# A change to a kernel

A Trainium2 kernel in raw Bass. Each change is traced through the code before it is run; then its result is given, and at the end why.

## The reference

~~~python
import numpy as np
import jax
import jax.numpy as jnp
def _softmax(x, axis=-1):
    return jax.nn.softmax(x, axis=axis)
def _gelu(x):
    return jax.nn.gelu(x, approximate=True)
def _silu(x):
    return jax.nn.silu(x)
def _sigmoid(x):
    return jax.nn.sigmoid(x)
def _layernorm(x, axis=-1, eps=1e-05):
    m = jnp.mean(x, axis=axis, keepdims=True)
    v = jnp.var(x, axis=axis, keepdims=True)
    return (x - m) / jnp.sqrt(v + eps)
def _scatter_add(tgt, idx, src, axis=0):
    return tgt.at[idx].add(src)
def _segment_sum(src, seg, n):
    return jax.ops.segment_sum(src, seg, n)
kernel_name = 'mk_macaron_d1_jaxref_r8_15e8fd'
def setup_inputs(seed: int=0):
    np.random.seed(seed)
    _w = jnp.asarray
    def _L0_attn_setup():
        import jax, jax.numpy as jnp
        import numpy as np
        D_MODEL = 128
        N_HEADS = 16
        WINDOW = 32
        SEQ = 512
        BATCH = 1
        NEG_INF = -1e+30
        key = jax.random.key(seed)
        ks = jax.random.split(key, 5)
        scale = 0.02
        inp = {'x': jax.random.normal(ks[0], (BATCH, SEQ, D_MODEL), jnp.float32)}
        for i, name in enumerate(['Wq', 'Wk', 'Wv', 'Wo']):
            inp[name] = jax.random.normal(ks[1 + i], (D_MODEL, D_MODEL), jnp.float32) * scale
        for name in ['bq', 'bk', 'bv', 'bo']:
            inp[name] = jnp.zeros((D_MODEL,), jnp.float32)
        return inp
    _L0_attn_in = _L0_attn_setup()
    def _L0_ffn_setup():
        import jax, jax.numpy as jnp
        import numpy as np
        D_MODEL = 128
        D_FF = 512
        NUM_EXPERTS = 8
        key = jax.random.key(seed)
        ks = jax.random.split(key, 8)
        scale_in = 1.0 / np.sqrt(D_MODEL)
        scale_ff = 1.0 / np.sqrt(D_FF)
        x = jax.random.normal(ks[0], (4, 256, D_MODEL), dtype=jnp.float32)
        gate_w = jax.random.uniform(ks[1], (NUM_EXPERTS, D_MODEL), jnp.float32, -scale_in, scale_in)
        gate_b = jax.random.uniform(ks[2], (NUM_EXPERTS,), jnp.float32, -scale_in, scale_in)
        expert_bias = jnp.zeros((NUM_EXPERTS,), dtype=jnp.float32)
        w1 = jax.random.uniform(ks[3], (NUM_EXPERTS, D_MODEL, D_FF), jnp.float32, -scale_in, scale_in)
        b1 = jax.random.uniform(ks[4], (NUM_EXPERTS, D_FF), jnp.float32, -scale_in, scale_in)
        w2 = jax.random.uniform(ks[5], (NUM_EXPERTS, D_FF, D_MODEL), jnp.float32, -scale_ff, scale_ff)
        b2 = jax.random.uniform(ks[6], (NUM_EXPERTS, D_MODEL), jnp.float32, -scale_ff, scale_ff)
        return {'x': x, 'gate_w': gate_w, 'gate_b': gate_b, 'expert_bias': expert_bias, 'w1': w1, 'b1': b1, 'w2': w2, 'b2': b2}
    _L0_ffn_in = _L0_ffn_setup()
    _d = {'L0_attn_x': _L0_attn_in['x'], 'L0_attn_Wq': _L0_attn_in['Wq'], 'L0_attn_bq': _L0_attn_in['bq'], 'L0_attn_Wk': _L0_attn_in['Wk'], 'L0_attn_bk': _L0_attn_in['bk'], 'L0_attn_Wv': _L0_attn_in['Wv'], 'L0_attn_bv': _L0_attn_in['bv'], 'L0_attn_Wo': _L0_attn_in['Wo'], 'L0_attn_bo': _L0_attn_in['bo'], 'L0_ffn_gate_w': _L0_ffn_in['gate_w'], 'L0_ffn_gate_b': _L0_ffn_in['gate_b'], 'L0_ffn_expert_bias': _L0_ffn_in['expert_bias'], 'L0_ffn_w1': _L0_ffn_in['w1'], 'L0_ffn_b1': _L0_ffn_in['b1'], 'L0_ffn_w2': _L0_ffn_in['w2'], 'L0_ffn_b2': _L0_ffn_in['b2']}
    _x0 = _d['L0_attn_x']
    _d['L0_attn_x'] = jax.random.normal(jax.random.fold_in(jax.random.key(seed), 1), (16, 256, 128), dtype=_x0.dtype)
    del _x0
    return _d
def reference(L0_attn_x, L0_attn_Wq, L0_attn_bq, L0_attn_Wk, L0_attn_bk, L0_attn_Wv, L0_attn_bv, L0_attn_Wo, L0_attn_bo, L0_ffn_gate_w, L0_ffn_gate_b, L0_ffn_expert_bias, L0_ffn_w1, L0_ffn_b1, L0_ffn_w2, L0_ffn_b2):
    def _L0_attn_ref(x, Wq, bq, Wk, bk, Wv, bv, Wo, bo):
        import jax, jax.numpy as jnp
        import numpy as np
        D_MODEL = 128
        N_HEADS = 16
        WINDOW = 32
        SEQ = 512
        BATCH = 1
        NEG_INF = -1e+30
        B, S, D = x.shape
        H = N_HEADS
        hd = D // H
        q = (x @ Wq + bq).reshape(B, S, H, hd).transpose(0, 2, 1, 3)
        k = (x @ Wk + bk).reshape(B, S, H, hd).transpose(0, 2, 1, 3)
        v = (x @ Wv + bv).reshape(B, S, H, hd).transpose(0, 2, 1, 3)
        scale = 1.0 / jnp.sqrt(jnp.asarray(hd, x.dtype))
        scores = jnp.einsum('bhqd,bhkd->bhqk', q, k) * scale
        i = jnp.arange(S)[:, None]
        j = jnp.arange(S)[None, :]
        allowed = (j <= i) & (i - j < WINDOW)
        scores = jnp.where(allowed, scores, NEG_INF)
        attn = jax.nn.softmax(scores, axis=-1)
        out = jnp.einsum('bhqk,bhkd->bhqd', attn, v)
        out = out.transpose(0, 2, 1, 3).reshape(B, S, D)
        return out @ Wo + bo
    def _L0_ffn_ref(x, gate_w, gate_b, expert_bias, w1, b1, w2, b2):
        import jax, jax.numpy as jnp
        import numpy as np
        D_MODEL = 128
        D_FF = 512
        NUM_EXPERTS = 8
        gate_logits = jnp.einsum('bsd,ed->bse', x, gate_w) + gate_b + expert_bias
        top_idx = jnp.argmax(gate_logits, axis=-1)
        out = jnp.zeros_like(x)
        for e in range(NUM_EXPERTS):
            mask = (top_idx == e)[..., None].astype(x.dtype)
            h = jax.nn.relu(jnp.einsum('bsd,df->bsf', x, w1[e]) + b1[e])
            y = jnp.einsum('bsf,fd->bsd', h, w2[e]) + b2[e]
            out = out + mask * y
        return out
    x = L0_attn_x
    x = x + 0.5 * _L0_ffn_ref(_layernorm(x, axis=-1), L0_ffn_gate_w, L0_ffn_gate_b, L0_ffn_expert_bias, L0_ffn_w1, L0_ffn_b1, L0_ffn_w2, L0_ffn_b2)
    x = x + _L0_attn_ref(_layernorm(x, axis=-1), L0_attn_Wq, L0_attn_bq, L0_attn_Wk, L0_attn_bk, L0_attn_Wv, L0_attn_bv, L0_attn_Wo, L0_attn_bo)
    x = x + 0.5 * _L0_ffn_ref(_layernorm(x, axis=-1), L0_ffn_gate_w, L0_ffn_gate_b, L0_ffn_expert_bias, L0_ffn_w1, L0_ffn_b1, L0_ffn_w2, L0_ffn_b2)
    return x
_drawn_inputs = setup_inputs
def setup_inputs(seed=0):
    import zlib
    import numpy as np
    out = dict(_drawn_inputs(seed))
    spreads = {'L0_attn_bq': (0.0, 0.8),
     'L0_attn_bk': (0.0, 0.8),
     'L0_attn_bv': (0.0, 0.301),
     'L0_attn_bo': (0.0, 0.1),
     'L0_ffn_expert_bias': (0.0, 0.1)}
    factors = {'L0_attn_Wq': 8.0, 'L0_attn_Wk': 8.0, 'L0_attn_Wv': 3.79}
    for name, (base, spread) in spreads.items():
        noise = np.random.default_rng([zlib.crc32(name.encode()), seed]).standard_normal(out[name].shape)
        drawn = base * np.exp(spread * noise) if base else spread * noise
        out[name] = jnp.asarray(drawn.astype(out[name].dtype))
    for name, factor in factors.items():
        out[name] = (out[name] * factor).astype(out[name].dtype)
    return out
~~~

## The kernel

This version passes the check below. Parts that the changes do not touch are left out, as marked.

~~~python
from contextlib import ExitStack
import numpy as np
import concourse.bass as bass
from concourse import mybir
F32 = mybir.dt.float32
BF16 = mybir.dt.bfloat16
I32 = mybir.dt.int32
ALU = mybir.AluOpType
ACT = mybir.ActivationFunctionType
AX = mybir.AxisListType
P = 128
BATCH, SEQ, D = 16, 256, 128
HEADS, HD, WINDOW = 16, 8, 32
EXPERTS, DFF = 8, 512
EPS = 1e-5
NEG = -1e30
TOKENS = BATCH * SEQ
TILES = TOKENS // P
HALF_TILES = TILES // 2
HALF_TOKENS = TOKENS // 2
GROUP = 4
GATES0 = TILES // GROUP
def gates(I):
    return (I + 1) * GATES0 // 2 if I < 2 else GATES0 + (I - 1) * BATCH // 2
FTILES = (HALF_TOKENS + EXPERTS * (P - 1)) // P
FLOOPS, FREST = divmod(FTILES, 4)
assert FREST == 3
EBITS = 3
EDIGITS = 24 // EBITS
EWORDS = -(-FTILES // EDIGITS)
FC = DFF // P
QB = 32
NQB = SEQ // QB
G4 = HEADS // 4
KPAD = QB + SEQ
VW = QB + 4
SCALE = float(HD) ** -0.5
AHEAD = 4
CONSTS = {}
_at = 0
for _name, _n in (("ident", P), ("mask", 2 * QB), ("mask_first", 2 * QB), ("head_col", 4),
                  ("before", P), ("rank_down", EXPERTS), ("tile_steps", HALF_TILES),
# ... lines 43 to 46 left out
N_CONSTS = _at
def constants():
    c = np.zeros((P, N_CONSTS), np.float32)
    def put(name, a):
        at, n = CONSTS[name]
        c[:, at:at + n] = np.broadcast_to(a, (P, n))
    p = np.arange(P)
    q, k = (p % QB)[:, None], np.arange(2 * QB)[None, :]
    allowed = np.where(k < QB, k > q, k - QB <= q)
    block = np.where(allowed, 0.0, NEG)
# ... lines 57 to 59 left out
    put("mask_first", no_previous)
    put("head_col", (p[:, None] // HD) % 4 == np.arange(4)[None, :])
    put("repeated", p[None, :] % QB == (p % QB)[:, None])
    put("previous", (p % QB)[:, None] > np.arange(QB)[None, :])
    put("quarter_col", (p // QB)[:, None] == np.arange(4)[None, :])
    put("before", p[:, None] < p[None, :])
    e = np.arange(EXPERTS)
    put("rank_down", (EXPERTS - e)[None, :])
    put("tile_steps", (P * np.arange(HALF_TILES))[None, :])
    put("earlier_expert", (e[None, :] < e[:, None]).reshape(1, -1))
    put("tile_number", np.arange(EWORDS * EDIGITS)[None, :])
    put("digit", (float(EXPERTS) ** np.arange(EDIGITS))[None, :])
    return c
ID_RUN = 4
def numbers():
    tile, p = np.arange(HALF_TILES + FTILES), np.arange(P)
    return np.repeat((tile[None, :] * P + p[:, None]).astype(np.int32), ID_RUN, axis=1)
def wait(eng, sem, value):
    if isinstance(value, int) and value <= 0:
        return
    eng.wait_ge(sem, value)
class Experts:
    def __init__(self, eng, name):
        self.eng = eng
        self.words = [eng.alloc_register(f"{name}_experts{w}") for w in range(EWORDS)]
        self.moved = eng.alloc_register(f"{name}_moved")
        self.spare = eng.alloc_register(f"{name}_spare")
    def load(self, table):
        for w, word in enumerate(self.words):
            self.eng.reg_load(word, table[0:1, w:w + 1])
    def next(self, k):
        e = (self.eng.snap(self.words[0]) // EXPERTS ** k) % EXPERTS
        return self.eng.snap(e, min_val=0, max_val=EXPERTS - 1)
    def move(self, n):
        bits = EBITS * n
        top = self.words[1:]
        self.take(self.moved, top[0], bits)
        for word, above in zip(top, top[1:] + [None]):
            self.eng.reg_alu(word, word, bits, ALU.logical_shift_right)
            if above is not None:
                self.take(self.spare, above, bits)
                self.eng.reg_alu(word, word, self.spare, ALU.add)
    def take(self, out, word, bits):
        self.eng.reg_alu(out, word, (1 << bits) - 1, ALU.bitwise_and)
        self.eng.reg_alu(out, out, EBITS * EDIGITS - bits, ALU.logical_shift_left)
    def passed(self, n):
        self.eng.reg_alu(self.words[0], self.words[0], EBITS * n, ALU.logical_shift_right)
        self.eng.reg_alu(self.words[0], self.words[0], self.moved, ALU.add)
class Chain:
    def __init__(self, eng, sem):
        self.eng, self.sem, self.base, self.k = eng, sem, 0, 0
    def then(self, ins):
        self.k += 1
        ins.then_inc(self.sem, 1)
        self.eng.wait_ge(self.sem, self.base + self.k)
    def enter(self, i, per):
        self.start, self.base, self.k, self.per = self.base + self.k, self.base + self.k + i * per, 0, per
    def leave(self, count):
        assert self.k == self.per, f"{self.k} steps in a loop's body"
        self.base, self.k = self.start + count * self.per, 0
def macaron(nc, x, Wq, bq, Wk, bk, Wv, bv, Wo, bo, gate_w, gate_b, expert_bias, w1, b1, w2, b2, consts, ids, out):
    with ExitStack() as ctx:
        def sb(name, shape, dt=F32):
            return ctx.enter_context(nc.sbuf_tensor(name, shape, dt))
        def sem(name):
            return ctx.enter_context(nc.semaphore(name))
        X = sb("X", [P, TILES, D])
        XN = sb("XN", [P, TILES, D])
        YG = sb("YG", [P, TILES, D])
# ... lines 129 to 132 left out
        WQ, WK, WV, WO = (sb(n, [P, D]) for n in ("WQ", "WK", "WV", "WO"))
        BQKV = sb("BQKV", [P, 3])
        BO = sb("BO", [P, D])
        GW = sb("GW", [P, EXPERTS])
        GB = sb("GB", [P, 2, EXPERTS])
        GBS = sb("GBS", [P, EXPERTS])
        C = sb("C", [P, N_CONSTS])
        def const(name):
            at, n = CONSTS[name]
            return C[:, at:at + n]
# ... lines 143 to 147 left out
        BQM = sb("BQM", [P, 4])
        GN = sb("GN", [P, 2, GROUP, D])
        GT = sb("GT", [P, 2, GROUP * D])
        L = sb("L", [P, TILES, EXPERTS])
# ... lines 152 to 178 left out
        hT = sb("hT", [P, 2, FC, P])
        ys = sb("ys", [P, 4, D])
        IDS = sb("IDS", [P, (HALF_TILES + FTILES) * ID_RUN], I32)
        token_of = sb("token_of", [P, FTILES, ID_RUN], I32)
        zeros = sb("zeros", [P, D])
        AN = sb("AN", [P, 2, 2, D])
        AT = sb("AT", [P, 2, SEQ])
        QH = sb("QH", [P, 2, NQB, 4 * QB])
        KS = sb("KS", [P, 2, KPAD])
        WVX = sb("WVX", [P, 4, 3, QB])
        VB = sb("VB", [P, 2, NQB * 2 * G4, VW])
        top = sb("top", [P, G4 * NQB])
        E = sb("E", [P, 2, G4 * NQB, QB])
        PT = sb("PT", [P, 2, G4 * NQB, QB])
        PU = sb("PU", [P, 2, G4 * NQB, QB])
        rden = sb("rden", [P, 2 * G4, 4])
        ON = sb("ON", [P, 2, D])
        OT = sb("OT", [P, SEQ])
        PS = ctx.enter_context(nc.psum_tensor("PS", [P, 8, 512], F32))
        BANK_ACT, BANK_DVE = 6, 7
        GATE_X_B, GATE_L_B = (BANK_ACT, 0), (BANK_DVE, 1)
        TURN_B, QK_B, V_B, O_B = 4, 5, 6, 7
        LOGITS_AT = 2 * G4 * VW
        XT_B, HA_B, HB_B, Y_B = (0, 1), (2, 3), (4, 5), (6, 7)
        xs_d = [nc.dram_tensor(f"sorted_x{h}", [FTILES * P, D], F32, kind="Internal").ap() for h in range(2)]
        ys_d = [nc.dram_tensor(f"sorted_y{h}", [FTILES * P, D], F32, kind="Internal").ap() for h in range(2)]
        ids_d = nc.dram_tensor("sorted_ids", [FTILES * P, ID_RUN], I32, kind="Internal").ap()
        y_d = nc.dram_tensor("y_by_token", [HALF_TOKENS + FTILES * P, D], F32, kind="Internal").ap()
# ... lines 207 to 250 left out
        token_of_loaded = sem("token_of_loaded")
        y_scattered = [sem(f"y_scattered{s}") for s in range(4)]
        y_back = [sem(f"y_back{q}") for q in range(4)]
        an_ready = sem("an_ready")
# ... lines 255 to 275 left out
        N_GATE, N_ATTENTION = 5, 7
        block = ctx.enter_context(nc.Block())
        def done(J):
            return AHEAD + J + 1
        def slot_free(J):
            return AHEAD + J - 1
        ID_SCATTERS = HALF_TILES // 4 * 16
        def transfers(I, s, slots, i):
            return (I * ((FTILES + slots - 1 - s) // slots) + i) * 16
        def store_out(eng, q):
            eng.wait_ge(dve_phase, 5 + q)
            o_t = out.rearrange("b s d -> (b s) d").rearrange("(t p) d -> p t d", p=P)
            eng.dma_start(o_t[:, 4 * q:4 * q + 4, :], X[:, 4 * q:4 * q + 4, :]).then_inc(out_stored, 16)
        @block.sync
        def _(sp):
            x_t = x.rearrange("b s d -> (b s) d").rearrange("(t p) d -> p t d", p=P)
            for q in range(4):
                tiles = slice(q * TILES // 4, (q + 1) * TILES // 4)
                sp.dma_start(X[:, tiles, :], x_t[:, tiles, :]).then_inc(x_loaded[q], 16)
            sp.wait_ge(w_gate, 16 * N_GATE)
            sp.wait_ge(zeros_ready, 1)
            for h in range(2):
                sp.dma_start(xs_d[h].rearrange("(j p) d -> p j d", p=P),
                             zeros[:].unsqueeze(1).broadcast_to([P, FTILES, D])).then_inc(pads_zeroed[h], 16)
            for dst, src in ((WQ, Wq), (WK, Wk), (WV, Wv), (WO, Wo), (BO, bo.partition_broadcast(P))):
                sp.dma_start(dst[:], src).then_inc(w_attention, 16)
            for c, b in ((1, bk), (2, bv)):
                sp.dma_start(BQKV[:, c:c + 1], b.rearrange("(p o) -> p o", o=1)).then_inc(w_attention, 16)
            sp.dma_start(IDS[:], ids).then_inc(ids_loaded, 16)
            sp.dma_start(W1[:], w1.rearrange("e d f -> d e f")).then_inc(w_ffn, 16)
            sp.dma_start(B1[:], b1).then_inc(w_ffn, 16)
            sp.dma_start(B2[:], b2.partition_broadcast(P)).then_inc(w_ffn, 16)
            sp.dma_start(W2[:], w2.rearrange("e (c p) n -> p e c n", p=P)).then_inc(w_ffn, 16)
            def load(I, j, s):
                sp.wait_ge(xt_full, done(I * FTILES + j - 4))
                sp.dma_start(xs[:, s, :], xs_d[I % 2][bass.ds(j * P, P), :]).then_inc(xs_loaded[s], 16)
            sp.wait_ge(ids_loaded, 16)
            sp.dma_start(ids_d.rearrange("(j p) w -> p j w", p=P),
                         IDS[:, HALF_TILES * ID_RUN:].rearrange("p (j w) -> p j w", w=ID_RUN)).then_inc(ids_filled, 16)
            def store(I, j, s):
                if I == 3:
                    return
                sp.wait_ge(y_ready, done(I * FTILES + j))
                sp.dma_start(ys_d[I % 2][bass.ds(j * P, P), :], ys[:, s, :]).then_inc(y_stored[s], 16)
            def begin_ffn(I):
                if I == 2:
                    for q in range(4):
                        sp.wait_ge(gathered[0][q], 64)
                if I == 3:
                    for s in range(4):
                        sp.wait_ge(y_scattered[s], ID_SCATTERS)
                    sp.dma_start(token_of[:], ids_d.rearrange("(j p) w -> p j w", p=P)).then_inc(token_of_loaded, 16)
                sp.wait_ge(scattered[I], 16 * HALF_TILES)
                sp.wait_ge(xt_full, done(I * FTILES - 1))
                for s in range(4):
                    load(I, s, s)
            def keep_normed():
                with sp.Fori(0, BATCH // 2) as i:
                    for s in range(2):
                        sp.wait_ge(gn_ready, i * 2 + (GATES0 + s + 1))
                        sp.dma_start(XN[:, bass.ds(i * 4 + 2 * s, 2), :], GN[:, s, 0:2]).then_inc(xn_copied[s], 16)
            begin_ffn(0)
            for I in range(4):
                with sp.Fori(0, FLOOPS - 1) as i:
                    for s in range(4):
                        load(I, i * 4 + 4 + s, s)
                        store(I, i * 4 + s, s)
                for j in range(FTILES - FREST - 4, FTILES):
                    if j + 4 < FTILES:
                        load(I, j + 4, j % 4)
                    if j == FTILES - 2 and I in (0, 2):
                        begin_ffn(I + 1)
                    store(I, j, j % 4)
                if I == 1:
                    keep_normed()
                    begin_ffn(2)
            for q in range(4):
                store_out(sp, q)
            for s in range(4):
                sp.wait_ge(y_scattered[s], ID_SCATTERS + transfers(1, s, 4, 0))
            for q in range(4):
                rows = slice(q * 4 * P, (q + 1) * 4 * P)
                sp.dma_start(YG[:, HALF_TILES + 4 * q:HALF_TILES + 4 * q + 4, :],
                             y_d[rows, :].rearrange("(t p) d -> p t d", p=P)).then_inc(y_back[q], 16)
            sp.wait_ge(out_stored, 16 * 8)
        @block.gpsimd
        def _(pool):
            pool.memset(zeros[:], 0.0).then_inc(zeros_ready, 1)
            chain = Chain(pool, pool_step)
            for s in range(2):
                pool.sem_inc(xn_copied[s], 16)
            pool.memset(ones_b[:], 1.0)
            pool.memset(eps[:], EPS)
            chain.then(pool.memset(minus_half[:], -0.5))
            pool.memset(VB[:], 0.0)
            pool.memset(KS[:], 0.0).then_inc(bufs_zeroed, 1)
            def spread(k, n):
                return range(HALF_TILES * k // n, HALF_TILES * (k + 1) // n)
            def scatter(I, tiles):
                pool.wait_ge(slots_ready, I + 1)
                if I < 2:
                    pool.wait_ge(gt_ready, AHEAD + gates(I))
                else:
                    for s in range(2):
                        pool.wait_ge(xn_copied[s], 16 + 64 * (I - 1))
                pool.wait_ge(pads_zeroed[I % 2], 16)
                for t in tiles:
                    pool.indirect_dma_start(
                        out=xs_d[I % 2], out_offset=bass.IndirectOffsetOnAxis(ap=slot[I][:, t:t + 1], axis=0),
                        in_=XN[:, (I % 2) * HALF_TILES + t, :], in_offset=None).then_inc(scattered[I], 16)
            def gather(I, tiles):
                for s in range(4):
                    pool.wait_ge(y_stored[s], 16 + transfers(I + 1, s, 4, 0))
                for t in tiles:
                    pool.indirect_dma_start(
                        out=YG[:, (I % 2) * HALF_TILES + t, :], out_offset=None, in_=ys_d[I % 2],
                        in_offset=bass.IndirectOffsetOnAxis(ap=slot[I][:, t:t + 1], axis=0)
                    ).then_inc(gathered[I][t // 4], 16)
            def rsqrt(first, n, norm):
                tiles = slice(first, first + n)
                pool.wait_ge(mv_ready, norm + 1)
                chain.then(pool.tensor_tensor(var_eps[:, tiles], mv[:, tiles, 1], eps[:, tiles], ALU.add))
                return pool.tensor_tensor(rstd[:, tiles], var_eps[:, tiles], minus_half[:, tiles], ALU.pow)
            def normalised(dst, b, k):
                pool.sem_inc(pool_waits, 1)
                chain.then(pool.tensor_tensor(dst, x_of(b), mv[:, k:k + 2, 0:1].broadcast_to([P, 2, D]), ALU.subtract))
                return pool.tensor_tensor(dst, dst, rstd[:, k:k + 2].unsqueeze(2).broadcast_to([P, 2, D]), ALU.mult)
            def x_of(b):
                return X[:, bass.ds(b * 2, 2), :]
            def add_ffn(b):
                pool.tensor_tensor(x_of(b), x_of(b), YG[:, bass.ds(b * 2, 2), :], ALU.add).then_inc(x_mid, 1)
            def mask_previous(b, s):
                pool.wait_ge(pt_ready, b + 1)
                wait(pool, pv_full, b - 1)
                pool.tensor_tensor(PU[:, s], PT[:, s], const("previous").unsqueeze(1).broadcast_to([P, G4 * NQB, QB]),
                                   ALU.mult).then_inc(pu_ready, 1)
            def step(b, s, have):
                if have(-1):
                    mask_previous(b - 1, 1 - s)
                if have(4) and not (isinstance(b, int) and b < 0):
                    add_ffn(b + 4)
                if not have(3) and not have(-3):
                    return
                o = 1 - s
                chain.then(rsqrt(4 * o, 4, b + (1 - FIRST_STEP)))
                if have(-3):
                    wait(pool, gx_full, GATES0 + b - 4 if have(-5) else 0)
                    wait(pool, xn_copied[o], b * 8 - (8 + 8 * o) if have(-5) else 0)
                    normalised(GN[:, o, 0:2], b - 3, 4 * o + 2).then_inc(gn_ready, 1)
                if have(3):
                    wait(pool, at_full, b + 2)
                    normalised(AN[:, o], b + 3, 4 * o).then_inc(an_ready, 1)
            for h in range(2):
                rsqrt(h * HALF_TILES, HALF_TILES, h).then_inc(rstd_ready, 1)
            for I in range(2):
                scatter(I, range(HALF_TILES))
            pool.wait_ge(w_attention, 16 * N_ATTENTION)
            pool.wait_ge(const_ready, 1)
            wv = WV[:].rearrange("p (g r j) -> p r g j", r=4, j=HD)
            for t, sign in enumerate((-1.0, 1.0, 1.0)):
                for r in range(4):
                    pool.tensor_scalar(WVX[:, r, t, :].rearrange("p (g j) -> p g j", j=HD), wv[:, r], sign, None, ALU.mult)
            chain.then(pool.tensor_copy(VB[:, :, :, QB:VW].rearrange("p s m h -> p (s m) h"),
                                        const("quarter_col").unsqueeze(1).broadcast_to([P, 2 * NQB * 2 * G4, 4])))
            pool.sem_inc(weights_turned, 1)
            gather(0, range(HALF_TILES))
            def before(b):
                for first, I in ((FIRST_STEP, 0), (LOOP[0], 1)):
                    if b == first:
                        for q in range(4):
                            pool.wait_ge(gathered[I][q], 64)
                if b == FIRST_STEP:
                    for first in range(-FIRST_STEP):
                        add_ffn(first)
            def after(b):
                if FFN_STEPS <= b < LOOP[0]:
                    gather(1, spread(b - FFN_STEPS, LOOP[0] - FFN_STEPS))
                if LOOP[1] <= b < BATCH:
                    scatter(2, spread(b - LOOP[1], BATCH - LOOP[1]))
            attention_schedule(pool, step, chain, STEPS_OF_POOL, before, after=after)
            scatter(3, range(HALF_TILES))
            pool.wait_ge(ids_filled, 16)
            for t in range(HALF_TILES):
                pool.indirect_dma_start(
                    out=ids_d, out_offset=bass.IndirectOffsetOnAxis(ap=slot[3][:, t:t + 1], axis=0),
                    in_=IDS[:, t * ID_RUN:(t + 1) * ID_RUN], in_offset=None).then_inc(y_scattered[t % 4], 16)
            pool.wait_ge(token_of_loaded, 16)
            for j in range(FTILES):
                pool.wait_ge(y_ready, done(3 * FTILES + j))
                pool.indirect_dma_start(
                    out=y_d, out_offset=bass.IndirectOffsetOnAxis(ap=token_of[:, j, 0:1], axis=0),
                    in_=ys[:, j % 4, :], in_offset=None).then_inc(y_scattered[j % 4], 16)
                if j < HALF_TILES:
                    gather(2, [j])
        @block.scalar
        def _(act):
            for dst, src in ((C[:], consts), (GW[:], gate_w), (GB[:, 0, :], gate_b.partition_broadcast(P)),
                             (GB[:, 1, :], expert_bias.partition_broadcast(P)),
                             (BQKV[:, 0:1], bq.rearrange("(p o) -> p o", o=1))):
                act.dma_start(dst, src).then_inc(w_gate, 16)
            e = Experts(act, "act")
            for c in (xt_ready, w2_ready, ha_ready, gt_ready):
                act.sem_inc(c, AHEAD)
            def gate_turned(G, s, tile, n, bank):
                act.wait_ge(gn_ready, G + 1)
                nc.scalar.copy(XN[:, bass.ds(tile, n), :], GN[:, s, 0:n, :])
                act.wait_ge(gx_full, G + 1)
                act.wait_ge(gl_full, AHEAD + G - 1)
                nc.scalar.copy(GT[:, s, 0:n * D], PS[:, bank, 0:n * D]).then_inc(gt_ready, 1)
            def ffn(I):
                def xte(j, s):
                    J = I * FTILES + j
                    act.wait_ge(xt_full, done(J))
                    act.wait_ge(hb_full, slot_free(J))
                    nc.scalar.copy(xT[:, s, :], PS[:, XT_B[s], 0:P]).then_inc(xt_ready, 1)
                def relu(j, s, expert):
                    act.wait_ge(ha_full, done(I * FTILES + j))
                    for c in range(FC // 2):
                        last = nc.scalar.activation(hT[:, s, c, :], PS[:, HA_B[s], c * P:(c + 1) * P], ACT.Relu,
                                                    bias=B1[:, bass.ds(expert, 1), c])
                    last.then_inc(ha_ready, 1)
                def place_w2(j, s, expert):
                    J = I * FTILES + j
                    act.wait_ge(y_full, slot_free(J))
                    nc.scalar.mul(w2s[:, s].rearrange("p c n -> p (c n)"),
                                  W2[:, bass.ds(expert, 1), :, :].rearrange("p o c n -> p (o c n)"),
                                  0.5).then_inc(w2_ready, 1)
                act.wait_ge(route_ready, I + 1)
                e.load(experts_of[I])
                xte(0, 0)
                xte(1, 1)
                place_w2(0, 0, e.next(0))
                relu(0, 0, e.next(0))
                with act.Fori(0, FLOOPS) as i:
                    for k in range(4):
                        j, s = i * 4 + k, k % 2
                        xte(j + 2, s)
                        relu(j + 1, 1 - s, e.next(k + 1))
                        place_w2(j + 1, 1 - s, e.next(k + 1))
                        if k == 1:
                            e.move(4)
                    e.passed(4)
                j = FLOOPS * 4
                xte(j + 2, 0)
                place_w2(j + 1, 1, e.next(1))
                relu(j + 1, 1, e.next(1))
                place_w2(j + 2, 0, e.next(2))
                relu(j + 2, 0, e.next(2))
                act.sem_inc(act_phase, 1)
            def at_copy(b, s):
                act.wait_ge(at_full, b + 1)
                wait(act, v_full, b - 1)
                nc.scalar.copy(AT[:, s, :], PS[:, TURN_B, 0:SEQ]).then_inc(at_ready, 1)
            def qk_copy(b, s):
                act.wait_ge(qk_full, b + 1)
                wait(act, s_full, b - 1)
                for h in range(4):
                    nc.scalar.activation(QH[:, s, :, h * QB:(h + 1) * QB],
                                         PS[:, QK_B, 0:SEQ].rearrange("p (k q) -> p k q", q=QB), ACT.Identity,
                                         bias=BQM[:, h:h + 1], scale=const("head_col")[:, h:h + 1])
                nc.scalar.activation(KS[:, s, QB:KPAD], PS[:, QK_B, SEQ:2 * SEQ], ACT.Identity,
                                     bias=BQKV[:, 1:2]).then_inc(qk_ready, 1)
            def copy_previous(b, s):
                act.wait_ge(s_full, b + 1)
                wait(act, pt_ready, b - 1)
                nc.scalar.copy(E[:, s], PS[:, 0:G4, :].rearrange("p g (m w k) -> p (g m) w k", w=2, k=QB)[:, :, 0, :]
                               ).then_inc(s_half, 1)
            def exp(b, s):
                act.wait_ge(s_ready, b + 1)
                e2 = E[:, s].rearrange("p m k -> p (m k)")
                nc.scalar.activation(e2, e2, ACT.Exp, scale=SCALE).then_inc(e_ready, 1)
            def gate_copy(b, s, beside):
                act.wait_ge(gx_full, GATES0 + b + 1)
                if beside:
                    act.wait_ge(ot_full, b + 3)
                act.wait_ge(gl_full, AHEAD + GATES0 + b - 1)
                nc.scalar.copy(GT[:, s, 0:2 * D], PS[:, TURN_B, SEQ:2 * SEQ]).then_inc(gt_ready, 1)
            def ot_bias(b):
                act.wait_ge(ot_full, b + 1)
                wait(act, o_full, b)
                nc.scalar.activation(OT[:], PS[:, TURN_B, 0:SEQ], ACT.Identity, bias=BQKV[:, 2:3]).then_inc(ot_ready, 1)
            def values(b, s):
                act.wait_ge(v_full, b + 1)
                wait(act, pv_full, b - 1)
                for r in range(4):
                    rows = slice(32 * r, 32 * r + 32)
                    last = nc.scalar.copy(VB[rows, s, :, r * HD:(r + 1) * HD],
                                          PS[rows, V_B, :].rearrange("p (m j) -> p m j", j=HD))
                last.then_inc(v_ready, 1)
            def step(b, s, have):
                if have(2):
                    at_copy(b + 2, s)
                if have(0):
                    values(b, s)
                if have(1):
                    copy_previous(b + 1, 1 - s)
                if have(0):
                    exp(b, s)
                if have(2):
                    qk_copy(b + 2, s)
                if have(-3):
                    gate_copy(b - 3, 1 - s, have(-1))
                if have(-1):
                    ot_bias(b - 1)
            act.wait_ge(const_ready, 1)
            act.wait_ge(bufs_zeroed, 1)
            for G in range(GATES0):
                gate_turned(G, G % 2, G * GROUP, GROUP, GATE_X_B[G % 2])
            act.wait_ge(w_ffn, 64)
            nc.scalar.mul(B2[:], B2[:], 0.5).then_inc(b2_halved, 1)
            act.sem_inc(act_phase, 1)
            ffn(0)
            ffn(1)
            act.wait_ge(w_attention, 16 * N_ATTENTION)
            act.wait_ge(weights_turned, 1)
            attention_schedule(act, step)
            act.sem_inc(act_phase, 1)
            ffn(2)
            ffn(3)
            for q in range(4, 8):
                store_out(act, q)
        @block.vector
        def _(dve):
            chain = Chain(dve, dve_step)
            e = Experts(dve, "dve")
            for c in (w1_ready, hb_ready, y_ready, gl_done):
                dve.sem_inc(c, AHEAD)
            for s in range(4):
                dve.sem_inc(y_stored[s], 16)
            def prepare_constants():
                def repeated(name, n):
                    return const(name).unsqueeze(1).broadcast_to([P, n, 2 * QB])
                def blocks(mask, at, n):
                    return mask[:, at * 2 * QB:(at + n) * 2 * QB].rearrange("p (m k) -> p m k", k=2 * QB)
                dve.wait_ge(w_gate, 16 * N_GATE)
                nc.vector.tensor_copy(repeated_b[:], const("repeated"))
                nc.vector.tensor_copy(before_b[:], const("before"))
                nc.vector.tensor_tensor(GBS[:], GB[:, 0, :], GB[:, 1, :], ALU.add)
                nc.vector.tensor_copy(blocks(mask_b, 0, 1), repeated("mask_first", 1))
                nc.vector.tensor_copy(blocks(mask_b, 1, NQB - 1), repeated("mask", NQB - 1))
                nc.vector.tensor_scalar(BQM[:], const("head_col"), BQKV[:, 0:1], None,
                                        ALU.mult).then_inc(const_ready, 1)
            def statistics(k, n):
                dve.sem_inc(norm_waits, 1)
                for t in range(k, k + n):
                    last = nc.vector.bn_aggr(mv[:, t, :], stats[:, t, :])
                return last
            def tile_statistics(tile, k):
                return nc.vector.bn_stats(stats[:, k, :], X[:, bass.ds(tile, 1), :].rearrange("p o d -> p (o d)"))
            def half_statistics(h):
                for t in range(HALF_TILES):
                    tile = h * HALF_TILES + t
                    if tile % (TILES // 4) == 0:
                        dve.wait_ge(x_loaded[tile // (TILES // 4)], 16)
                        dve.sem_inc(norm_waits, 1)
                    last = nc.vector.bn_stats(stats[:, tile, :], X[:, tile, :])
                chain.then(last)
                statistics(h * HALF_TILES, HALF_TILES).then_inc(mv_ready, 1)
            def gate_norm(G):
                dve.wait_ge(gt_ready, AHEAD + G - 1)
                for t in range(GROUP):
                    tile = G * GROUP + t
                    last = nc.vector.tensor_scalar(GN[:, G % 2, t, :], X[:, tile, :], mv[:, tile, 0:1],
                                                   rstd[:, tile:tile + 1], ALU.subtract, ALU.mult)
                last.then_inc(gn_ready, 1)
            def gate_logits(G, tile, n, bank, at=2 * D):
                dve.wait_ge(gl_full, AHEAD + G + 1)
                nc.vector.tensor_tensor(
                    L[:, bass.ds(tile, n), :], PS[:, bank, at:at + n * EXPERTS].rearrange("p (t e) -> p t e", t=n),
                    GBS[:].unsqueeze(1).broadcast_to([P, n, EXPERTS]), ALU.add).then_inc(gl_done, 1)
            def route(I, meanwhile=lambda: None):
                shape = [P, HALF_TILES, EXPERTS]
                logits = L[:, (I % 2) * HALF_TILES:(I % 2 + 1) * HALF_TILES, :]
                dve.wait_ge(gl_done, AHEAD + gates(I))
                chain.then(nc.vector.tensor_reduce(r_max[:], logits, AX.X, ALU.max))
                chain.then(nc.vector.tensor_tensor(r_a[:], logits, r_max[:].unsqueeze(2).broadcast_to(shape),
                                                   ALU.is_ge))
# ... lines 653 to 660 left out
                chain.then(nc.vector.tensor_tensor(
                    r_steps[:], r_cnt[:].unsqueeze(2).broadcast_to([P, EXPERTS, HALF_TILES]),
                    const("tile_steps").unsqueeze(1).broadcast_to([P, EXPERTS, HALF_TILES]), ALU.is_gt))
                chain.then(nc.vector.tensor_reduce(r_tiles[:], r_steps[:], AX.X, ALU.add))
                chain.then(nc.vector.tensor_tensor(
                    r_pre[:], r_tiles[:].unsqueeze(1).broadcast_to([P, EXPERTS, EXPERTS]),
                    const("earlier_expert").rearrange("p (e f) -> p e f", e=EXPERTS), ALU.mult))
                chain.then(nc.vector.tensor_reduce(r_first[:], r_pre[:], AX.X, ALU.add))
                chain.then(nc.vector.scalar_tensor_tensor(
                    out=r_a[:], in0=r_first[:].unsqueeze(1).broadcast_to(shape), scalar=float(P),
                    in1=PS[:, BANK_DVE, 0:P].rearrange("p (t e) -> p t e", e=EXPERTS), op0=ALU.mult, op1=ALU.add))
                chain.then(nc.vector.tensor_tensor(r_b[:], r_a[:], onehot[:], ALU.mult))
                chain.then(nc.vector.tensor_reduce(r_slot[:], r_b[:], AX.X, ALU.add))
                nc.vector.tensor_copy(slot[I][:], r_slot[:]).then_inc(slots_ready, 1)
                chain.then(nc.vector.tensor_tensor(r_end[:], r_first[:], r_tiles[:], ALU.add))
                chain.then(nc.vector.tensor_tensor(
                    r_ge[:], const("tile_number").unsqueeze(2).broadcast_to([P, EWORDS * EDIGITS, EXPERTS]),
                    r_end[:].unsqueeze(1).broadcast_to([P, EWORDS * EDIGITS, EXPERTS]), ALU.is_ge))
                chain.then(nc.vector.tensor_reduce(r_et[:], r_ge[:], AX.X, ALU.add))
                chain.then(nc.vector.tensor_scalar(r_et[:], r_et[:], float(EXPERTS - 1), None, ALU.min))
                chain.then(nc.vector.tensor_tensor(
                    r_digits[:], r_et[:].rearrange("p (w k) -> p w k", k=EDIGITS),
                    const("digit").unsqueeze(1).broadcast_to([P, EWORDS, EDIGITS]), ALU.mult))
                chain.then(nc.vector.tensor_reduce(r_words[:], r_digits[:], AX.X, ALU.add))
                nc.vector.tensor_copy(experts_of[I][:], r_words[:]).then_inc(route_ready, 1)
            def place_w1(s, expert):
                nc.vector.tensor_copy(w1s[:, s, :], W1[:, bass.ds(expert, 1), :].rearrange("p o f -> p (o f)")
                                      ).then_inc(w1_ready, 1)
            def begin_ffn(I):
                dve.wait_ge(w_ffn, 64)
                dve.wait_ge(route_ready, I + 1)
                e.load(experts_of[I])
                place_w1(0, e.next(0))
                place_w1(1, e.next(1))
            def ffn(I, before_last=lambda: None):
                def relu(j, s, expert):
                    dve.wait_ge(hb_full, done(I * FTILES + j))
                    for c in range(FC // 2, FC):
                        k = c - FC // 2
                        last = nc.vector.tensor_scalar(hT[:, s, c, :], PS[:, HB_B[s], k * P:(k + 1) * P],
                                                       B1[:, bass.ds(expert, 1), c], 0.0, ALU.add, ALU.max)
                    last.then_inc(hb_ready, 1)
                def add_b2(j, s, i, expert):
                    J = I * FTILES + j
                    dve.wait_ge(y_full, done(J))
                    if I < 3:
                        dve.wait_ge(y_stored[s], 16 + transfers(I, s, 4, i))
                    else:
                        dve.wait_ge(y_scattered[s], ID_SCATTERS + 16 * i)
                    nc.vector.tensor_tensor(ys[:, s, :], PS[:, Y_B[s % 2], 0:D],
                                            B2[:, bass.ds(expert, 1), :].rearrange("p o f -> p (o f)"),
                                            ALU.add).then_inc(y_ready, 1)
                relu(0, 0, e.next(0))
                with dve.Fori(0, FLOOPS) as i:
# ... lines 715 to 730 left out
            def add_ffn(tile, n):
                xt = X[:, tile:tile + n, :]
                return nc.vector.tensor_tensor(xt, xt, YG[:, tile:tile + n, :], ALU.add)
            def pack(b, s):
                sc = PS[:, 0:G4, :].rearrange("p g (m w k) -> p (g m) w k", w=2, k=QB)
                dve.wait_ge(s_half, b + 1)
                nc.vector.tensor_tensor(E[:, s], E[:, s], sc[:, :, 1, :], ALU.max).then_inc(s_read, 1)
            def subtract_max(b, s):
                dve.wait_ge(s_read, b + 1)
                dve.sem_inc(norm_waits, 1)
                chain.then(nc.vector.tensor_reduce(top[:], E[:, s], AX.X, ALU.max))
                nc.vector.tensor_tensor(E[:, s], E[:, s], top[:].unsqueeze(2).broadcast_to([P, G4 * NQB, QB]),
                                        ALU.subtract).then_inc(s_ready, 1)
            def turn(b, s):
                dve.wait_ge(e_ready, b + 1)
                wait(dve, pv_full, b - 1)
                nc.vector.transpose(PT[:, s], E[:, s]).then_inc(pt_ready, 1)
            def normalise(b):
                sums = PS[:, O_B, 0:2 * G4 * VW].rearrange("p (m w) -> p m w", w=VW)
                dve.wait_ge(pv_full, b + 1)
                chain.then(nc.vector.reciprocal(rden[:], sums[:, :, QB:VW]))
                wait(dve, ot_full, b)
                nc.vector.tensor_tensor(ON[:].rearrange("p u (g h j) -> p (u g) h j", g=G4, j=HD),
                                        sums[:, :, 0:QB].rearrange("p m (h j) -> p m h j", j=HD),
                                        rden[:].unsqueeze(3).broadcast_to([P, 2 * G4, 4, HD]),
                                        ALU.mult).then_inc(on_ready, 1)
            def residual(b):
                dve.wait_ge(o_full, b + 1)
                xt = X[:, bass.ds(b * 2, 2), :]
                nc.vector.tensor_tensor(xt, xt, PS[:, O_B, 0:2 * D].rearrange("p (t n) -> p t n", t=2),
                                        ALU.add).then_inc(o_read, 1)
            def step(b, s, have):
                if have(0):
# ... lines 764 to 796 left out
            def ffn_ahead(I):
                def ahead():
                    dve.sem_inc(dve_phase, 1)
                    begin_ffn(I)
                return ahead
            for h in range(2):
# ... lines 803 to 806 left out
                for G in range(first, end):
# ... lines 808 to 810 left out
                    gate_logits(G, G * GROUP, GROUP, GATE_L_B[G % 2])
                route(h, ffn_ahead(0) if h == 1 else lambda: None)
            dve.wait_ge(b2_halved, 1)
            ffn(0)
            begin_ffn(1)
            def first_norms():
                for b in range(FIRST_STEP, FFN_STEPS):
                    straight_step(step, b)
            ffn(1, first_norms)
            dve.sem_inc(dve_phase, 1)
            def after_loop():
                route(2)
                dve.sem_inc(dve_phase, 1)
# ... lines 824 to 829 left out
            def first_half():
                for q in range(4):
                    dve.wait_ge(gathered[2][q], 64)
                    add_ffn(4 * q, 4).then_inc(dve_phase, 1)
# ... lines 834 to 838 left out
        def _(pe):
            for c in (xt_full, ha_full, hb_full, y_full, gl_full):
                pe.sem_inc(c, AHEAD)
            def mm(*a, **k):
                return nc.tensor.matmul(*a, skip_group_check=True, **k)
            def gate_turn(G, s, n, bank, at=0):
                pe.wait_ge(gn_ready, G + 1)
                for t in range(n):
                    last = nc.tensor.transpose(PS[:, bank, at + t * P:at + (t + 1) * P], GN[:, s, t, :], ident)
                last.then_inc(gx_full, 1)
            def gate_mm(G, s, n, bank, at=2 * D):
                pe.wait_ge(gt_ready, AHEAD + G + 1)
                for t in range(n):
                    last = mm(PS[:, bank, at + t * EXPERTS:at + (t + 1) * EXPERTS], GT[:, s, t * P:(t + 1) * P],
                              GW[:], start=True, stop=True)
                last.then_inc(gl_full, 1)
            def route(I):
                pe.wait_ge(oh_ready, I + 1)
                pe.wait_ge(gl_done, AHEAD + gates(I))
                oh = onehot[:].rearrange("p t e -> p (t e)")
                mm(PS[:, BANK_DVE, 0:P], before_b[:], oh, start=True, stop=False)
                for k in range(1, HALF_TILES):
                    mm(PS[:, BANK_DVE, k * EXPERTS:P], ones_b[:], oh[:, 0:P - k * EXPERTS], start=False, stop=False)
                for k in range(HALF_TILES):
                    last = mm(PS[:, BANK_DVE, P:P + EXPERTS], ones_b[:], oh[:, k * EXPERTS:(k + 1) * EXPERTS],
                              start=False, stop=(k == HALF_TILES - 1))
                last.then_inc(rank_full, 1)
            def ffn(I):
                def turn_x(j, s, i):
                    pe.wait_ge(xs_loaded[s], 16 + transfers(I, s, 4, i))
                    nc.tensor.transpose(PS[:, XT_B[s % 2], 0:P], xs[:, s, :], ident).then_inc(xt_full, 1)
                def up(j, s):
                    J = I * FTILES + j
                    pe.wait_ge(xt_ready, done(J))
                    pe.wait_ge(w1_ready, done(J))
                    for bank, full, half in ((HA_B[s], ha_full, 0), (HB_B[s], hb_full, FC // 2)):
                        for c in range(FC // 2):
                            f = (half + c) * P
                            last = mm(PS[:, bank, c * P:(c + 1) * P], w1s[:, s, f:f + P], xT[:, s, :],
                                      start=True, stop=True)
                        last.then_inc(full, 1)
                def down(j, s):
                    J = I * FTILES + j
                    pe.wait_ge(w2_ready, done(J))
                    pe.wait_ge(ha_ready, done(J))
                    pe.wait_ge(hb_ready, done(J))
                    for c in range(FC):
                        last = mm(PS[:, Y_B[s], 0:D], hT[:, s, c, :], w2s[:, s, c, :],
                                  start=(c == 0), stop=(c == FC - 1))
                    last.then_inc(y_full, 1)
# ... lines 889 to 904 left out
            def turn_a(b, s):
                pe.wait_ge(an_ready, b + 1)
                for t in range(2):
                    last = nc.tensor.transpose(PS[:, TURN_B, t * P:(t + 1) * P], AN[:, s, t, :], ident)
                last.then_inc(at_full, 1)
            def project_qk(b, s):
                pe.wait_ge(at_ready, b + 1)
                mm(PS[:, QK_B, 0:SEQ], WQ[:], AT[:, s, :], start=True, stop=True)
                mm(PS[:, QK_B, SEQ:2 * SEQ], WK[:], AT[:, s, :], start=True, stop=True).then_inc(qk_full, 1)
            def project_v(b, s):
                for k in range(NQB):
                    n = 3 if k + 1 < NQB else 2
                    for r in range(4):
                        last = mm(PS[32 * r:32 * r + 32, V_B, 2 * k * QB:(2 * k + n) * QB],
                                  AT[:, s, k * QB:(k + 1) * QB], WVX[:, r, 0:n, :].rearrange("p t c -> p (t c)"),
                                  start=(k == 0), stop=True)
                last.then_inc(v_full, 1)
            def scores(b, s):
                pe.wait_ge(qk_ready, b + 1)
                wait(pe, s_read, b)
                for g in range(G4):
                    r = slice(32 * g, 32 * g + 32)
                    mm(PS[:, g, :], repeated_b[r, :], mask_b[r, :], start=True, stop=False)
                for k in range(NQB):
                    for g in range(G4):
                        r = slice(32 * g, 32 * g + 32)
                        last = mm(PS[:, g, 2 * k * QB:2 * (k + 1) * QB], QH[r, s, k, :],
                                  KS[r, s, k * QB:(k + 2) * QB], start=False, stop=True)
                last.then_inc(s_full, 1)
            def weigh(b, s):
# ... lines 935 to 937 left out
                for u in range(2):
                    for g in range(G4):
# ... lines 940 to 944 left out
                        for c in range(4):
                            k = 4 * u + c
                            if k:
                                last = mm(PS[32 * c:32 * c + 32, O_B, at:at + QB], PU[:, s, g * NQB + k, :],
                                          VB[:, s, 2 * k * G4 + g, 0:QB], start=False, stop=True)
                last.then_inc(pv_full, 1)
            def turn_o(b):
                pe.wait_ge(on_ready, b + 1)
                for t in range(2):
                    last = nc.tensor.transpose(PS[:, TURN_B, t * P:(t + 1) * P], ON[:, t, :], ident)
                last.then_inc(ot_full, 1)
            def project_o(b):
                pe.wait_ge(ot_ready, b + 1)
                for t in range(2):
                    mm(PS[:, O_B, t * D:(t + 1) * D], ident[:, 0:1].broadcast_to([P, P]), BO[:], start=True, stop=False)
                    last = mm(PS[:, O_B, t * D:(t + 1) * D], OT[:, t * P:(t + 1) * P], WO[:],
                              start=False, stop=True)
                last.then_inc(o_full, 1)
            def step(b, s, have):
# ... lines 964 to 1025 left out
            def after_loop():
                route(2)
                pe.wait_ge(dve_phase, 3)
# ... lines 1029 to 1037 left out
FIRST_STEP, LAST_STEP = -4, BATCH + 4
LOOP = (4, BATCH - 4)
FFN_STEPS = -1
def straight_step(step, b):
    step(b, b % 2, lambda k: 0 <= b + k < BATCH)
def attention_schedule(eng, step, chain=None, steps=0, before=lambda b: None, after_loop=lambda: None,
                       after=lambda b: None, first=FIRST_STEP):
    def straight(b):
        before(b)
        straight_step(step, b)
        after(b)
# ... lines 1049 to 1062 left out
STEPS_OF_DVE = 3
STEPS_OF_POOL = 4
_INS = ["L0_attn_x", "L0_attn_Wq", "L0_attn_bq", "L0_attn_Wk", "L0_attn_bk", "L0_attn_Wv", "L0_attn_bv",
        "L0_attn_Wo", "L0_attn_bo", "L0_ffn_gate_w", "L0_ffn_gate_b", "L0_ffn_expert_bias", "L0_ffn_w1",
        "L0_ffn_b1", "L0_ffn_w2", "L0_ffn_b2"]
def kernel(**inputs):
    import concourse.bacc as bacc
    from concourse.bass_utils import run_bass_kernel_spmd
    nc = bacc.Bacc("TRN2", target_bir_lowering=False, num_devices=1)
    arrays, args = {}, []
    for name, a in [(n, inputs[n]) for n in _INS] + [("constants", constants()), ("numbers", numbers())]:
# ... lines 1074 to 1080 left out
        args.append(nc.dram_tensor(f"in_{name}", a.shape, mybir.dt.from_np(a.dtype), kind="ExternalInput").ap())
    args.append(nc.dram_tensor("out_x", (BATCH, SEQ, D), F32, kind="ExternalOutput").ap())
# ... lines 1083 to 1086 left out
~~~

## The check

Each version is built for the chip and then run in the instruction-level simulator with its race detector on. The run must end, and the outputs must be finite and agree with the reference within bounds. A version can fail by a data race, a semaphore race, a deadlock, NaN or inf, wrong values, a read of memory that it has not written, or a refusal by the build. The simulator fills memory that was never written with NaN and refuses most reads of bytes that still belong to an earlier tile.

## Change 1, to the kernel above

~~~diff
--- before.py
+++ after.py
@@ -464,7 +464,7 @@
                 pool.wait_ge(y_ready, done(3 * FTILES + j))
                 pool.indirect_dma_start(
                     out=y_d, out_offset=bass.IndirectOffsetOnAxis(ap=token_of[:, j, 0:1], axis=0),
-                    in_=ys[:, j % 4, :], in_offset=None).then_inc(y_scattered[j % 4], 16)
+                    in_=ys[:, j % 4, :], in_offset=None, compute_op=ALU.add).then_inc(y_scattered[j % 4], 16)
                 if j < HALF_TILES:
                     gather(2, [j])
         @block.scalar
~~~

### Trace

1. The diff has one hunk, in the gpsimd block after `pool.wait_ge(token_of_loaded, 16)`. The indirect DMA from `ys[:, j % 4, :]` into `y_d` gains `compute_op=ALU.add`. It touches DRAM `y_d`, SBUF `ys` slots 0 to 3, the index column `token_of[:, j, 0:1]` and `y_scattered[j % 4]`. No shape, index or count changes.

2. Is the operand legal? The DMA is issued from gpsimd, source and destination are both F32, and the Trainium skill's page "DMA: Bandwidth & Descriptors" gives per-element accumulate to the software descriptor path of GpSimd. No cast is involved and no PSUM is touched. Nothing in the printed call gives the build grounds to refuse it.

3. Do the counts still match? FTILES = (2048 + 8·127)//128 = 3064//128 = 23, so FLOOPS = 5 and FREST = 3. `ID_SCATTERS` is 16//4·16 = 64. The id scatters put 64 on each of the four semaphores. For j = 0 the DMA raises `y_scattered[0]` from 64 to 80, for j = 11 it raises `y_scattered[3]` to 112, and for j = 22 it raises `y_scattered[2]` to 64 + 6·16 = 160. The `.then_inc` keeps its 16. The vector wait `ID_SCATTERS + 16 * i` for ys slot s, and the final sync wait `ID_SCATTERS + transfers(1, s, 4, 0)`, see the same values: transfers is 6·16 for s = 0, 1, 2 and 5·16 for s = 3. No hang arises from the edit.

4. Can a destination row occur twice? The indirect scatter rule asks for unique indices within one DMA, and an accumulate must not overlap another access of the same bytes. `numbers()` gives tile·128 + p. `ids_d` is first filled from `IDS[:, HALF_TILES * ID_RUN:]`, that is values 2048 and up, all distinct. The 16 id scatters then overwrite the occupied slots with token numbers 0 to 2047, each token at its own slot. `pool.wait_ge(ids_filled, 16)` orders the fill before them, and `sp.wait_ge(y_scattered[s], ID_SCATTERS)` orders them before the load of `token_of`. Each row number therefore occurs once over all 23 DMAs. Concurrent accumulates hit disjoint rows, which answers the lost-update question. The largest row is 2048 + 23·128 − 1 = 4991, inside the 4992 rows of `y_d`.

5. Is `ys` ready and stable while it is read? `pool.wait_ge(y_ready, done(3 * FTILES + j))` stands before the DMA, and `add_b2` waits for `y_scattered[s]` before it rewrites the slot. The source side is as ordered as it was with a plain write.

6. The accumulate has a new read: the previous content of `y_d` rows. Who writes those bytes first? `y_d` is `nc.dram_tensor("y_by_token", ..., kind="Internal")`. The printed uses are this scatter and the sync load `y_d[rows, :]`. The zero fill `sp.dma_start(xs_d[h]...)` from `zeros` covers only `xs_d[0]` and `xs_d[1]`, and the `ids_filled` DMA writes `ids_d`. No printed line clears `y_d`. With the plain write, initial content did not matter, because every token row was overwritten.

7. Trips: at j = 0 the 128 rows named by `token_of[:, 0, 0:1]` hold NaN fill, and NaN + ys is NaN. At j = 11 another 128 rows behave the same way, since by step 4 none was written earlier. At j = 22 likewise. After all trips rows 0 to 2047 are NaN.

8. Does that reach the output? After the `y_scattered` waits, sync loads rows 0 to 2047 into `YG[:, HALF_TILES + 4 * q: ...]` and raises `y_back[q]`. The vector tail is left out (`ffn` and the lines after it partly left out), so the consuming add is not visible. `add_ffn(tile, n)` adds YG into X, and `store_out` for q = 4 to 7 stores those X tiles.

9. `gather(2, [j])` is the neighbour on the queue. It reads `ys_d[0]` and writes the first half of YG, so it shares no bytes with `y_d`.

10. Weighing: semaphores, operand legality and row uniqueness hold. The certain fault on every schedule is the accumulate onto unwritten `y_d`. It may be reported as a read of unwritten memory, but the fill is NaN and the DMA carries it on arithmetically, so the expected first sign is NaN in `y_d`, YG or the second half of the output.

Verdict before the run: it produces NaN or inf (chance of passing: 4 in 100).

### Result

The version produced NaN or inf.

~~~text
NonfiniteError: y_by_token has 65536 nan elements, 100%
~~~

## Trying a fix

Steps 6 and 7 found it. `y_by_token` is `y_d`; 65536 elements at 100% match one sync load of `y_d[rows, :]`, 4·128 rows of 128. The repair must zero `y_d` and order that before gpsimd's first accumulate. The existing `ids_filled` wait can carry it.

~~~diff
--- before.py
+++ after.py
@@ -313,4 +313,6 @@
             sp.dma_start(ids_d.rearrange("(j p) w -> p j w", p=P),
                          IDS[:, HALF_TILES * ID_RUN:].rearrange("p (j w) -> p j w", w=ID_RUN)).then_inc(ids_filled, 16)
+            sp.dma_start(y_d.rearrange("(j p) d -> p j d", p=P),
+                         zeros[:].unsqueeze(1).broadcast_to([P, HALF_TILES + FTILES, D])).then_inc(ids_filled, 16)
             def store(I, j, s):
                 if I == 3:
@@ -455,5 +457,5 @@
             attention_schedule(pool, step, chain, STEPS_OF_POOL, before, after=after)
             scatter(3, range(HALF_TILES))
-            pool.wait_ge(ids_filled, 16)
+            pool.wait_ge(ids_filled, 32)
             for t in range(HALF_TILES):
                 pool.indirect_dma_start(
~~~

The fill covers 39·128 = 4992 rows, all of `y_d`, and sync has already waited for `zeros_ready`. Waiting for 32 counts both DMAs in full, so each accumulate adds to a landed zero. No SBUF or semaphore is added. The remaining risks are a left-out use of `ids_filled` and a race report between successive accumulates if their rows are treated as overlapping. The row numbers are distinct, so a pass is likely. Chance of passing: 85 in 100.

The patched version passed the check.

The run confirms that a zeroed `y_d` ends the NaN and raised the forecast's feared race report nowhere; the patched version was not run on a chip. It cures the fault and keeps the accumulate. Each of rows 0 to 2047 receives one add, so there the accumulate onto zero leaves the values that the plain write left. The cure needs zeros only in rows 0 to 2047, which sync loads later; the fill also covers the 2944 rows above them, whose contents no printed line reads except the accumulate itself. The two hunks were tested only together. The wait for 32 also stands before the id scatters, which need only the `ids_d` fill.

## Why change 1 failed

The deciding rule is that an accumulating DMA reads its destination before it writes it, so that destination needs a defined value first. That the accumulate reads its destination first is in the Trainium skill's "DMA: Bandwidth & Descriptors"; the need for a defined value follows from that read. The NaN fill is the simulator's. Before the change each loaded row was simply overwritten, which needed no initial value. A chip would be harmed too (not run): the sum would include whatever HBM held in those rows.

The trace in hindsight. The forecast was right, and by the true cause. Step 6 decided it by asking who writes `y_d` before the new read; step 7 carried the NaN through the rows. The result settles the doubt left in step 10: the report is of NaN, not of an unwritten read, and it names DRAM `y_by_token`, not `YG` or the output. Step 8 rested partly on the left-out vector tail, but the failure does not need that tail. The trace named no second fault, and the patched version showed none.

To carry over. When a DMA's plain write becomes an accumulate, find the line that gives each destination row whose result is used its starting value before the first add to that row; unique rows and unchanged semaphore counts do not supply it.
